# A change to a kernel

A Trainium2 kernel in raw Bass. Each change is traced through the code before it is run; then its result is given, and at the end why.

## The inputs

From the reference program:

~~~python
kernel_name = 'mk_prb_d1_jaxref_r4_4adf6a'
~~~

The reference program's inputs, by name, type and shape:

~~~text
L0_attn_x: float32 [1, 2048, 512]
L0_attn_x_q: float32 [1, 1, 512]
L0_attn_x_k: float32 [1, 1, 512]
L0_attn_x_v: float32 [1, 1, 512]
L0_attn_Wq: float32 [512, 512]
L0_attn_Wk: float32 [512, 512]
L0_attn_Wv: float32 [512, 512]
L0_attn_emb0: float32 [1, 1, 512]
L0_attn_emb1: float32 [1, 1, 512]
L0_ffn_Wr: float32 [64, 512]
L0_ffn_router_bias: float32 [64]
L0_ffn_affinity: float32 [64, 4]
L0_ffn_te_W1: float32 [256, 512]
L0_ffn_te_b1: float32 [256]
L0_ffn_te_W2: float32 [4, 256]
L0_ffn_te_b2: float32 [4]
L0_ffn_Wg: float32 [64, 512, 128]
L0_ffn_Wu: float32 [64, 512, 128]
L0_ffn_Wd: float32 [64, 128, 512]
L0_ffn_Sg: float32 [2, 512, 512]
L0_ffn_Su: float32 [2, 512, 512]
L0_ffn_Sd: float32 [2, 512, 512]
~~~

## The kernel

This version passes the check below. Parts that the changes do not touch are left out, as marked.

~~~python
from contextlib import ExitStack, contextmanager
import concourse.bass as bass
from concourse import mybir
ALU = mybir.AluOpType
# ... lines 5 to 10 stand in the diff
U32 = mybir.dt.uint32
P = 128
N = 2048
D = 512
DC = D // P
NT = N // P
CH = 512
NCH = N // CH
TPC = CH // P
H = 8
DH = D // H
VW = DH + 1
E = 64
K = 4
F = 128
NS = 8
SLOTS = NT * NS
SCORES_FREE, PROBS_FREE, SUMS_FREE, ROWS_FREE = 2, 4, 2, 2
WCOLS = DC * 2 * F + D
EPS = 1e-5
THRESHOLD = 0.001
ND = 4
assert (K * N + E * (P - 1)) // P <= SLOTS <= P
ROW_E0, ROW_E1, ROW_AFF, ROW_RB, ROW_B2 = 0, D, 2 * D, 2 * D + ND * E, 2 * D + ND * E + E
# ... lines 35 to 37 left out
def at_least(eng, sem, value):
    if not (isinstance(value, int) and value <= 0):
        eng.wait_ge(sem, value)
class Own:
    def __init__(self, eng, sem):
        self.eng, self.sem, self.base, self.n = eng, sem, 0, 0
    def mark(self, ins):
        ins.then_inc(self.sem, 1)
        self.n += 1
    def wait(self):
        self.eng.wait_ge(self.sem, self.base + self.n)
    def step(self, ins):
        self.mark(ins)
        self.wait()
    @contextmanager
    def loop(self, trips, per_trip, first=0):
# ... lines 54 to 59 left out
def slot_steps(step, loop):
    for f in range(NS + 1):
        step(0, f, 0)
    with loop(NT - 2) as i:
        for f in range(1, NS + 1):
            step(i * NS, f, i)
    for f in range(1, NS):
# ... lines 67 to 125 stand in the diff
        ident = sb("ident", [P, P])
        iota_e = sb("iota_e", [P, E])
        iota_s = sb("iota_s", [P, P], F16)
        tok_i = sb("tok_i", [P, NT])
        part_i = sb("part_i", [P, 1])
        before = sb("before", [P, P], BF16)
# ... lines 132 to 152 left out
        eid_row = sb("eid_row", [1, SLOTS], I32)
        slotf = sb("slotf", [P, K, NT])
        sloti = sb("sloti", [P, NT, K], U32)
        hii = sb("hii", [P, K, NT], I32)
        hif = sb("hif", [P, K, NT])
        lof = sb("lof", [P, K, NT])
# ... lines 159 to 168 stand in the diff
        dve_own, act_own, pool_own = sem("dve_own"), sem("act_own"), sem("pool_own")
        consts = sem("consts")
        var_eps, rstd_ok, xn_ok, xn_out = sem("var_eps"), sem("rstd_ok"), sem("xn_ok"), sem("xn_out")
        xT_ps, xT_ok, xm_ok = sem("xT_ps"), sem("xT_ok"), sem("xm_ok")
        lg_ps, h1_ps, h1_ok, h1b_ok, z_ps, z_ok, z_exp = (sem(n) for n in (
            "lg_ps", "h1_ps", "h1_ok", "h1b_ok", "z_ps", "z_ok", "z_exp"))
        lg_shift, lg_exp, onehot_ok, rank_ps, count_ps = (sem(n) for n in (
            "lg_shift", "lg_exp", "onehot_ok", "rank_ps", "count_ps"))
        pair_ok, list_ps, eid_ok, eid_ps, idx_ok, eidrow_ok, route_read = (sem(n) for n in (
# ... lines 178 to 193 stand in the diff
        block = ctx.enter_context(nc.Block())
        chunks = list(range(NCH))[::-1]
        units = [(hh, c) for hh in range(2) for c in chunks]
        pairs = [(v, p) for v, (_, c) in enumerate(units) for p in range(2 * (c + 1))]
        NU, NP = len(units), len(pairs)
        first_pair = [min(n for n, (w, _) in enumerate(pairs) if w == v) for v in range(NU)]
        def last_of(v):
            return first_pair[v] + 2 * (units[v][1] + 1)
# ... lines 202 to 204 left out
        def _(sp):
            xv = x.rearrange("(t p) d -> p t d", p=P)
            for g in range(NCH):
                sp.dma_start(xs[:, g * TPC:(g + 1) * TPC, :], xv[:, g * TPC:(g + 1) * TPC, :]).then_inc(x_in[g], 16)
            sp.dma_start(cols_sb[:, :], cols).then_inc(cols_in, 16)
            sp.dma_start(wr_sb, wr).then_inc(wr_in, 16)
            sp.dma_start(te1_sb, te1).then_inc(te_in, 16)
            sp.dma_start(te2_sb[:, :, :], te2).then_inc(te_in, 16)
            for m in range(3):
                sp.dma_start(wq_sb[:, m], wqkv[m]).then_inc(w_in[m], 16)
            sp.dma_start(rows_sb[:, :], rows.to_broadcast([P, ROW_COLS])).then_inc(rows_in, 16)
            xnv = xn_dram.rearrange("(t p) d -> p t d", p=P)
# ... lines 217 to 257 stand in the diff
                sp.dma_start(ov[:, c * TPC:(c + 1) * TPC, :], acc[:, c * TPC:(c + 1) * TPC, :]).then_inc(fin_out, 16)
            sp.wait_ge(fin_out, 16 * NCH)
        @block.gpsimd
        def _(pool):
            own = Own(pool, pool_own)
            own.mark(pool.memset(ident[:, :], 0.0))
            own.mark(pool.memset(ones_b[:, :], 1.0))
            own.mark(pool.memset(before[:, :], 1.0))
# ... lines 266 to 272 stand in the diff
            own.step(pool.iota(part_i[:, :], [[0, 1]], base=0, channel_multiplier=1, allow_small_or_imprecise_dtypes=True))
            own.step(pool.affine_select(out=ident[:, :], in_=ident[:, :], compare_op=ALU.not_equal, fill=1.0, base=0,
                                        pattern=[[-1, P]], channel_multiplier=1))
            pool.affine_select(out=before[:, :], in_=before[:, :], compare_op=ALU.is_gt, fill=0.0, base=0,
                               pattern=[[1, P]], channel_multiplier=-1).then_inc(consts, 1)
            for g in range(NCH):
# ... lines 279 to 282 left out
            for c in range(NCH):
                pool.wait_ge(xT_ok, (c + 1) * TPC)
                if c:
                    pool.wait_ge(mixed[1], c)
# ... lines 287 to 296 left out
            def gather(s, r):
                own.step(pool.tensor_copy(idx_now[:, r:r + 1], idx[:, bass.ds(s, 1)]))
                pool.nop(nofuse=True)
                pool.indirect_dma_start(out=xg[:, r, :], out_offset=None, in_=xn_dram,
                                        in_offset=bass.IndirectOffsetOnAxis(ap=idx_now[:, r:r + 1], axis=0)).then_inc(
                    xg_in[r], 16)
            pool.wait_ge(xn_out, 16 * NCH)
            pool.wait_ge(idx_ok, 1)
# ... lines 305 to 307 left out
            def step(base, f, i):
                s = base + f
                if f and (not isinstance(s, int) or s + 3 < SLOTS):
                    pool.wait_ge(gt_ps, s)
                    gather(s + 3, (f + 3) % 4)
            slot_steps(step, lambda n: own.loop(n, NS, 1))
            pool.wait_ge(y_out[0], 16 * SLOTS // 2)
            pool.wait_ge(y_out[1], 16 * SLOTS // 2)
            pool.wait_ge(sh_ps, SLOTS)
            def gather_rows(m, q):
                pool.wait_ge(combined, m * TPC + (q - 1 + ROWS_FREE))
                own.step(pool.tensor_copy(idx_now[:, q % 2 * K:q % 2 * K + K], sloti[:, bass.ds(m * -TPC + (NT - TPC + q), 1), :].rearrange("p t k -> p (t k)")))
                pool.nop(nofuse=True)
                for k in range(K):
                    pool.indirect_dma_start(
                        out=yrows[:, q % 2, k, :], out_offset=None, in_=y_dram,
                        in_offset=bass.IndirectOffsetOnAxis(ap=idx_now[:, q % 2 * K + k:q % 2 * K + k + 1], axis=0)).then_inc(
                        yrows_in[q % 2], 16)
            with own.loop(H // 2, TPC) as m:
                for v, (hh, c) in enumerate(units):
                    if v % NCH < 2:
                        gather_rows(m, 2 * hh + v % NCH)
                    for q in range(2):
                        n = first_pair[v] + 2 * c + q
                        pool.wait_ge(p_ok, m * NP + (n + 1 + SCORES_FREE))
# ... lines 333 to 340 left out
        def _(act):
            own = Own(act, act_own)
            for t in range(NT):
                act.wait_ge(xT_ps, t + 1)
                act.activation(xnT[:, :, 1 + t * P:1 + (t + 1) * P], psum[:, t % 2, :].rearrange("p (c n) -> p c n", c=DC),
                               ACT.Copy).then_inc(xT_ok, 1)
            act.wait_ge(h1_ps, 1)
            act.wait_ge(cols_in, 16)
            for j in range(2):
                g = act.activation(h1[:, j:j + 1], psum[:, 6, j:j + 1], ACT.Gelu, bias=cols_sb[:, COL_B1 + j:COL_B1 + j + 1],
                                   scale=1.0 / N)
            g.then_inc(h1_ok, 1)
            def values(c):
# ... lines 354 to 399 stand in the diff
                    o = first_column(units[v][1], p)
                    act.wait_ge(s_ps, m * NP + (n + 1))
                    act.wait_ge(pv_ps, m * NP + (n + 1))
                    act.activation(pr[:, n % 4, :, o:CH], psum[:, 2 * (n % 2):2 * (n % 2) + 2, o:CH], ACT.Exp,
                                   scale=4.0).then_inc(p_ok, 1)
        @block.tensor
        def _(pe):
            pe.wait_ge(consts, 1)
            for t in range(NT):
                pe.wait_ge(xn_ok, t + 1)
                at_least(pe, xT_ok, t - 1)
                for d in range(DC):
                    mm = pe.transpose(psum[:, t % 2, d * P:(d + 1) * P], xs[:, t, d * P:(d + 1) * P], ident[:, :])
                mm.then_inc(xT_ps, 1)
            pe.wait_ge(wr_in, 16)
            pe.wait_ge(xT_ok, NT)
            for t in range(NT):
                for d in range(DC):
                    mm = pe.matmul(psum[:, 4 + t // 8, (t % 8) * E:(t % 8 + 1) * E], xnT[:, d, 1 + t * P:1 + (t + 1) * P],
# ... lines 419 to 422 left out
            for j in range(2):
                for d in range(DC):
                    mm = pe.matmul(psum[:, 6, j:j + 1], te1_sb[:, d, j * P:(j + 1) * P], xm[:, 0, d:d + 1],
                                   start=d == 0, stop=d == DC - 1)
            mm.then_inc(h1_ps, 1)
            def project(c):
                for m in range(3):
                    pe.wait_ge(w_in[m], 16)
                    pe.wait_ge(vmixed if m == 2 else mixed[m], c + 1)
                    for n in range(DC):
# ... lines 433 to 440 left out
                        for d in range(DC):
                            if m < 2:
                                mm = pe.matmul(psum[:, u % 4, :], wq_sb[:, m, d, n * P:(n + 1) * P], mix[:, m, d, :],
                                               start=d == 0, stop=d == DC - 1)
                            else:
                                mm = pe.matmul(psum[:, u % 4, :], mix[:, 2, d, n * P:(n + 1) * P], wq_sb[:, 2, d, :],
# ... lines 447 to 450 left out
            for j in range(2):
                mm = pe.matmul(psum[:, 7, 0:ND], h1b[:, j, :], te2_sb[:, j, :], start=j == 0, stop=j == 1)
# ... lines 453 to 455 left out
            for m, w in ((0, before), (1, ones_b)):
                for b in range(2):
                    for k in range(K):
                        mm = pe.matmul(psum[:, 4 + 2 * m + b, :], w[:, :], oh[:, k, b * 8:(b + 1) * 8, :].rearrange("p t e -> p (t e)"),
                                       start=k == 0, stop=k == K - 1)
                mm.then_inc(count_ps if m else rank_ps, 1)
            project(2)
            for n in range(K * NT):
                pe.wait_ge(pair_ok, n + 1)
                mm = pe.matmul(psum[:, 4, 0:P], list_a[:, n % 4, :], list_b[:, n % 4, :], start=n == 0, stop=n == K * NT - 1)
                mm.then_inc(list_ps, 1)
            pe.wait_ge(eid_ok, 1)
            pe.matmul(psum[0:1, 6, 0:P], eid[:, :], ident[:, :], start=True, stop=True).then_inc(eid_ps, 1)
# ... lines 469 to 526 stand in the diff
                    v, p = pairs[n]
# ... lines 528 to 538 stand in the diff
                    v, p = pairs[n]
                    hh, c = units[v]
                    pe.wait_ge(p_ok, m * NP + (n + 1 + SCORES_FREE))
                    if p >= 2 * c:
# ... lines 543 to 545 left out
                    for j in range(2):
                        o = max(2 * p + j - TPC * c, 0) * P
                        mm = pe.matmul(psum[0:VW, 4 + v % 2, o:CH], vst[:, hh, 2 * p + j, :], pr[:, n % 4, j, o:CH],
                                       start=2 * p + j == 0, stop=2 * p + j == TPC * (c + 1) - 1)
                    mm.then_inc(pv_ps, 1)
                def back(v):
                    pe.wait_ge(oT_ok, m * NU + (v + 1 + SUMS_FREE))
                    pe.wait_ge(o_read, m * NU + (v + 1))
                    for t in range(TPC):
                        mm = pe.transpose(psum[:, 6 + v % 2, t * VW:(t + 1) * VW], osb[:, t * P:(t + 1) * P], ident[0:VW, 0:VW])
# ... lines 556 to 566 left out
        def _(dve):
# ... lines 568 to 586 left out
            dve.tensor_tensor(xm[:, 0, :], xm[:, 0, :], xm[:, 1, :], ALU.add).then_inc(xm_ok, 1)
            def shift_mix(m, c):
                dve.wait_ge(xx_ok, c + 1)
                if c:
                    dve.wait_ge(proj_ps, (c - 1) * 3 * DC + (m + 1) * DC)
                for d in range(DC):
                    ins = dve.scalar_tensor_tensor(mix[:, m, d], xx[:, d], cols_sb[:, m * DC + d:m * DC + d + 1],
                                                   xnT[:, d, c * CH + 1:(c + 1) * CH + 1], ALU.mult, ALU.add)
                ins.then_inc(mixed[m], 1)
            def trigger(m, c):
                for n in range(DC):
                    u = c * 3 * DC + m * DC + n
                    dve.wait_ge(proj_ps, u + 1)
                    own.mark(dve.tensor_scalar(low, psum[:, u % 4, :], THRESHOLD, 0.5, ALU.is_gt, ALU.subtract))
# ... lines 601 to 608 stand in the diff
            dve.wait_ge(h1_ok, 1)
            for j in range(2):
                ins = dve.tensor_copy(h1b[:, j, :], h1[:, j:j + 1].to_broadcast([P, P]))
            ins.then_inc(h1b_ok, 1)
# ... lines 613 to 619 left out
            dve.tensor_scalar(td[:, 8:9], td[:, 10:11], -1.0, None, ALU.mult).then_inc(z_ok, 1)
# ... lines 621 to 642 left out
            for k in range(K):
                ins = dve.tensor_tensor(oh[:, k], iota_e[:, :].unsqueeze(1).to_broadcast([P, NT, E]),
# ... lines 645 to 687 left out
            def pair(n):
# ... lines 689 to 691 left out
                dve.tensor_scalar(list_b[:, n % 4, :], iota_s[:, :], hif[:, k, t:t + 1], tok_i[:, t:t + 1],
                                  ALU.is_equal, ALU.mult).then_inc(pair_ok, 1)
# ... lines 694 to 696 left out
            for n in range(K * NT):
                pair(n)
            dve.wait_ge(list_ps, K * NT)
            dve.tensor_copy(idx[:, :], psum[:, 4, 0:P]).then_inc(idx_ok, 1)
            dve.wait_ge(eid_ps, 1)
# ... lines 702 to 744 stand in the diff
            dve.nop(nofuse=True).then_inc(o_read, SUMS_FREE)
            dve.nop(nofuse=True).then_inc(o_ps, 1)
            dve.nop(nofuse=True).then_inc(combined, ROWS_FREE)
            for c in chunks:
                dve.wait_ge(acc_in[c], 16)
            def combine(m, q):
                tile = m * -TPC + (NT - TPC + q)
                dve.wait_ge(yrows_in[q % 2], m * (16 * K * 2) + 16 * K * (q // 2 + 1))
                dst = acc[:, bass.ds(tile, 1), :].rearrange("p a d -> p (a d)")
                for k in range(K):
                    ins = dve.scalar_tensor_tensor(dst, yrows[:, q % 2, k, :], wgt[:, k, bass.ds(tile, 1)], dst, ALU.mult, ALU.add)
                    if k < K - 1:
                        own.step(ins)
                ins.then_inc(combined, 1)
                dve.wait_ge(combined, m * TPC + (q + 1 + ROWS_FREE))
            with own.loop(H // 2, NU * 2 + TPC * (K - 1)) as m:
                for v, (hh, c) in enumerate(units):
# ... lines 762 to 782 stand in the diff
        dve.tensor_scalar(xs[:, t, :], xs[:, t, :], mv[:, t, 0:1], rstd[:, t:t + 1], ALU.subtract, ALU.mult).then_inc(xn_ok, 1)
def kernel(**inputs):
    import numpy as np
    import concourse.bacc as bacc
# ... lines 787 to 819 left out
~~~

## The check

Each version is built for the chip and then run in the instruction-level simulator with its race detector on. The run must end, and the outputs must be finite and agree with the reference within bounds. A version can fail by a data race, a semaphore race, a deadlock, NaN or inf, wrong values, a read of memory that it has not written, or a refusal by the build. The simulator fills memory that was never written with NaN and refuses most reads of bytes that still belong to an earlier tile.

## Change 1, to the kernel above

~~~diff
--- before.py
+++ after.py
@@ -5,6 +5,7 @@
 ACT = mybir.ActivationFunctionType
 AX_X = mybir.AxisListType.X
 F32 = mybir.dt.float32
+F32R = mybir.dt.float32r
 BF16 = mybir.dt.bfloat16
 F16 = mybir.dt.float16
 I32 = mybir.dt.int32
@@ -67,59 +68,17 @@
         step((NT - 1) * NS, f, NT - 1)
 def build(nc, x, wqkv, cols, rows, wr, te1, te2, wshared, wexperts, out):
     with ExitStack() as ctx:
-        def sb(name, shape, dt=F32):
-            return ctx.enter_context(nc.sbuf_tensor(name, shape, dt))
+        def sb(name, shape, dt=F32, phase=ctx):
+            return phase.enter_context(nc.sbuf_tensor(name, shape, dt))
         def sem(name):
             return ctx.enter_context(nc.semaphore(name))
         xn_dram = nc.dram_tensor("xn_dram", [N, D], F32, kind="Internal").ap()
         part_dram = nc.dram_tensor("part_dram", [NT, P, D], F32, kind="Internal").ap()
         y_dram = nc.dram_tensor("y_dram", [SLOTS * P, D], F32, kind="Internal").ap()
+        q_dram = nc.dram_tensor("q_dram", [D, N], BF16, kind="Internal").ap()
+        k_dram = nc.dram_tensor("k_dram", [D, N], BF16, kind="Internal").ap()
+        v_dram = nc.dram_tensor("v_dram", [H, P, NT, VW], F32, kind="Internal").ap()
         y_slots = y_dram.rearrange("(s p) d -> s p d", p=P)
-        reg_a = sb("reg_a", [P, NS * WCOLS])
-        wq_sb = reg_a[:, 0:3 * DC * D].rearrange("p (m c n) -> p m c n", m=3, c=DC)
-        mix = reg_a[:, 3 * DC * D:6 * DC * D].rearrange("p (m c n) -> p m c n", m=3, c=DC)
-        sw = reg_a[:, :].rearrange("p (u n) -> p u n", u=NS)
-        acc = reg_a[:, 0:NT * D].rearrange("p (t d) -> p t d", t=NT)
-        yrows = reg_a[:, NT * D:NT * D + 2 * K * D].rearrange("p (b k d) -> p b k d", b=2, k=K)
-        reg_b = sb("reg_b", [P, NT * D])
-        xs = reg_b[:, :].rearrange("p (t d) -> p t d", t=NT)
-        lg = reg_b[:, 0:1024].rearrange("p (t e) -> p t e", t=NT)
-        lb = reg_b[:, 1024:2048].rearrange("p (t e) -> p t e", t=NT)
-        ex = reg_b[:, 2048:3072].rearrange("p (t e) -> p t e", t=NT)
-        pos = reg_b[:, 3072:4096].rearrange("p (t e) -> p t e", t=NT)
-        prod = reg_b[:, 4096:5120].rearrange("p (t e) -> p t e", t=NT)
-        oh = reg_b[:, 5120:7168].bitcast(BF16).rearrange("p (k t e) -> p k t e", k=K, t=NT)
-        cum = reg_b[:, 7168:8192].rearrange("p (t e) -> p t e", t=NT)
-        ew = reg_b[:, 0:4 * WCOLS].rearrange("p (r n) -> p r n", r=4)
-        xg = reg_b[:, 4 * WCOLS:4 * WCOLS + 4 * D].rearrange("p (r d) -> p r d", r=4)
-        reg_c = sb("reg_c", [P, 4608])
-        xx = reg_c[:, 0:DC * CH].rearrange("p (c n) -> p c n", c=DC)
-        low = reg_c[:, 2048:2304].bitcast(BF16)
-        high = reg_c[:, 2304:2560].bitcast(BF16)
-        te1_sb = reg_c[:, 2560:3584].rearrange("p (c n) -> p c n", c=DC)
-        wr_sb = reg_c[:, 3584:3840].rearrange("p (c n) -> p c n", c=DC)
-        h1b = reg_c[:, 3840:4096].rearrange("p (j n) -> p j n", j=2)
-        list_a = reg_c[:, 4096:4352].bitcast(F16).rearrange("p (r n) -> p r n", r=4)
-        list_b = reg_c[:, 4352:4608].bitcast(F16).rearrange("p (r n) -> p r n", r=4)
-        xgT = reg_c[:, 0:1024].rearrange("p (b c n) -> p b c n", b=2, c=DC)
-        xst = reg_c[:, 1024:1536].rearrange("p (c n) -> p c n", c=DC)
-        sg = reg_c[:, 1536:1792].rearrange("p (u n) -> p u n", u=2)
-        hb = reg_c[:, 1792:2048].rearrange("p (u n) -> p u n", u=2)
-        hT = reg_c[:, 2048:2304].rearrange("p (u n) -> p u n", u=2)
-        ysb = reg_c[:, 2304:3328].rearrange("p (b n) -> p b n", b=2)
-        psh = reg_c[:, 3328:3840]
-        xt = reg_c[:, 3840:4352]
-        pr = reg_c[:, 0:4096].rearrange("p (r j n) -> p r j n", r=4, j=2)
-        xo = reg_c[:, 4096:4352].rearrange("p (t d) -> p t d", t=TPC)
-        rden = reg_c[:, 4352:4356]
-        XW = N + 8
-        xnT_t = sb("xnT", [P, DC * XW])
-        xnT = xnT_t[:, :].rearrange("p (c n) -> p c n", c=DC)
-        keys = xnT_t[:, 0:N].bitcast(BF16).rearrange("p (h n) -> p h n", h=2)
-        vst = xnT_t[:, N:N + 2 * NT * VW].rearrange("p (h t v) -> p h t v", h=2, t=NT)
-        osb = xnT_t[0:VW, N + 2 * NT * VW:N + 2 * NT * VW + CH]
-        bits = [sb("qbits", [P, DC, N], BF16), sb("kbits", [P, DC, N], BF16)]
-        vals = sb("vals", [P, NT, H * VW])
         rows_sb = sb("rows_sb", [P, ROW_COLS])
         cols_sb = sb("cols_sb", [P, COL_COLS])
         te2_sb = sb("te2_sb", [P, 2, ND])
@@ -159,10 +118,65 @@
         idx = sb("idx", [P, SLOTS], U32)
         idx_now = sb("idx_now", [P, 2 * K], U32)
         psum = ctx.enter_context(nc.psum_tensor("psum", [P, 8, CH], F32))
+        with ExitStack() as front:
+            reg_b = sb("reg_b", [P, NT * D], phase=front)
+            reg_c = sb("reg_c", [P, 4608], phase=front)
+            XW = N + 8
+            xnT = sb("xnT", [P, DC, XW], phase=front)
+            reg_a = sb("reg_a", [P, 6 * DC * D], phase=front)
+            bits = [sb("qbits", [P, DC, N], BF16, front), sb("kbits", [P, DC, N], BF16, front)]
+            vals = sb("vals", [P, H, NT, VW], phase=front)
+        wq_sb = reg_a[:, 0:3 * DC * D].rearrange("p (m c n) -> p m c n", m=3, c=DC)
+        mix = reg_a[:, 3 * DC * D:6 * DC * D].rearrange("p (m c n) -> p m c n", m=3, c=DC)
+        xs = reg_b[:, :].rearrange("p (t d) -> p t d", t=NT)
+        lg = reg_b[:, 0:1024].rearrange("p (t e) -> p t e", t=NT)
+        lb = reg_b[:, 1024:2048].rearrange("p (t e) -> p t e", t=NT)
+        ex = reg_b[:, 2048:3072].rearrange("p (t e) -> p t e", t=NT)
+        pos = reg_b[:, 3072:4096].rearrange("p (t e) -> p t e", t=NT)
+        prod = reg_b[:, 4096:5120].rearrange("p (t e) -> p t e", t=NT)
+        oh = reg_b[:, 5120:7168].bitcast(BF16).rearrange("p (k t e) -> p k t e", k=K, t=NT)
+        cum = reg_b[:, 7168:8192].rearrange("p (t e) -> p t e", t=NT)
+        xx = reg_c[:, 0:DC * CH].rearrange("p (c n) -> p c n", c=DC)
+        low = reg_c[:, 2048:2304].bitcast(BF16)
+        high = reg_c[:, 2304:2560].bitcast(BF16)
+        te1_sb = reg_c[:, 2560:3584].rearrange("p (c n) -> p c n", c=DC)
+        wr_sb = reg_c[:, 3584:3840].rearrange("p (c n) -> p c n", c=DC)
+        h1b = reg_c[:, 3840:4096].rearrange("p (j n) -> p j n", j=2)
+        list_a = reg_c[:, 4096:4352].bitcast(F16).rearrange("p (r n) -> p r n", r=4)
+        list_b = reg_c[:, 4352:4608].bitcast(F16).rearrange("p (r n) -> p r n", r=4)
+        with ExitStack() as middle:
+            sraw = sb("sraw", [P, 2 * WCOLS + 16], phase=middle)
+            eraw = sb("eraw", [P, 4, WCOLS], phase=middle)
+            xg = sb("xg", [P, 4, D], phase=middle)
+            ew_r = [sb(f"ew_r{b}", [P, 2, WCOLS], F32R, middle) for b in range(2)]
+            xT_r = sb("xT_r", [P, 2, 2, DC, P], F32R, middle)
+            xst_r = sb("xst_r", [P, 2, DC, P], F32R, middle)
+            xtile = sb("xtile", [P, D], phase=middle)
+            h_r = sb("h_r", [P, 2, 2, P], F32R, middle)
+            hb = sb("hb", [P, 2, F], phase=middle)
+            sg = sb("sg", [P, 2, F], phase=middle)
+            ysb = sb("ysb", [P, 2, D], phase=middle)
+            psh = sb("psh", [P, D], phase=middle)
+            xt = sb("xt", [P, D], phase=middle)
+            sw_r = sb("sw_r", [P, NS, 2, WCOLS], F32R, middle)
+        with ExitStack() as end:
+            keys = sb("keys", [DH, 2, N], BF16, end)
+            queries = sb("queries", [DH, 2, N], BF16, end)
+            vst = sb("vst", [P, 2, NT, VW], phase=end)
+            osb_t = sb("osb", [VW, CH], phase=end)
+            xo = sb("xo", [P, TPC, DH], phase=end)
+            rden = sb("rden", [P, TPC], phase=end)
+            pr = sb("pr", [P, 4, 2, CH], phase=end)
+            acc = sb("acc", [P, NT, D], phase=end)
+            yrows = sb("yrows", [P, 2, K, D], phase=end)
+        osb = osb_t[:, :]
         def gate_up(w, c):
             return w[:, c * 2 * F:(c + 1) * 2 * F]
         def down(w):
             return w[:, DC * 2 * F:WCOLS]
+        UP, DOWN, ALL = slice(0, DC * 2 * F), slice(DC * 2 * F, WCOLS), slice(0, WCOLS)
+        def as_f32(ap):
+            return ap.bitcast(F32)
         x_in = [sem(f"x_in{g}") for g in range(NCH)]
         rows_in, cols_in, te_in, wr_in = sem("rows_in"), sem("cols_in"), sem("te_in"), sem("wr_in")
         w_in = [sem(f"w_in{m}") for m in range(3)]
@@ -178,16 +192,21 @@
             "pair_ok", "list_ps", "eid_ok", "eid_ps", "idx_ok", "eidrow_ok", "route_read"))
         xx_ok, mixed, vmixed = sem("xx_ok"), [sem("mixed_q"), sem("mixed_k")], sem("vmixed")
         proj_ps, bits_read, v_read = sem("proj_ps"), sem("bits_read"), sem("v_read")
-        sw_in = [sem(f"sw_in{f}") for f in range(NS)]
+        sw_in = [sem(f"sw_in{b}") for b in range(2)]
         ew_in = [sem(f"ew_in{r}") for r in range(4)]
         xg_in = [sem(f"xg_in{r}") for r in range(4)]
-        gt_ps, xgT_ok, stage_ok = sem("gt_ps"), sem("xgT_ok"), sem("stage_ok")
-        gu_ps, silu_ok, h_ok, hT_ps, hT_ok = ([sem(f"{n}_moe"), sem(f"{n}_shared")] for n in (
-            "gu_ps", "silu_ok", "h_ok", "hT_ps", "hT_ok"))
+        bits_ok, bits_out, v_out = sem("bits_ok"), sem("bits_out"), sem("v_out")
+        xtile_in, st_ps, gt_ps = sem("xtile_in"), sem("st_ps"), sem("gt_ps")
+        x_high, x_low, st_high, st_low = sem("x_high"), sem("x_low"), sem("st_high"), sem("st_low")
+        eup_high, eup_low, edn_high, edn_low = sem("eup_high"), sem("eup_low"), sem("edn_high"), sem("edn_low")
+        sw_high, sw_low = sem("sw_high"), sem("sw_low")
+        gu_ps, silu_ok, h_ok, hT_ps, hT_high, hT_low = ([sem(f"{n}_moe"), sem(f"{n}_shared")] for n in (
+            "gu_ps", "silu_ok", "h_ok", "hT_ps", "hT_high", "hT_low"))
         y_ps, y_ok, y_out = sem("y_ps"), sem("y_ok"), [sem("y_out0"), sem("y_out1")]
         sh_ps, part_ok, part_out, xt_in = sem("sh_ps"), sem("part_ok"), sem("part_out"), sem("xt_in")
         sh_read = sem("sh_read")
-        staged, acc_in, combined = sem("staged"), [sem(f"acc_in{c}") for c in range(NCH)], sem("combined")
+        head_in = [sem("head_in0"), sem("head_in1")]
+        acc_in, combined = [sem(f"acc_in{c}") for c in range(NCH)], sem("combined")
         yrows_in = [sem("yrows_in0"), sem("yrows_in1")]
         s_ps, p_ok, masked, pv_ps, oT_ok, o_ps, o_read, unit_ok, fin_out = (sem(n) for n in (
             "s_ps", "p_ok", "masked", "pv_ps", "oT_ok", "o_ps", "o_read", "unit_ok", "fin_out"))
@@ -217,41 +236,82 @@
             for g in range(NCH):
                 sp.wait_ge(xn_ok, (g + 1) * TPC)
                 sp.dma_start(xnv[:, g * TPC:(g + 1) * TPC, :], xs[:, g * TPC:(g + 1) * TPC, :]).then_inc(xn_out, 16)
-            def load_expert(s, slot_in_ring):
+            def load_expert(s, r):
                 e = sp.value_load(eid_row[0:1, bass.ds(s, 1)], min_val=0, max_val=E - 1)
-                sp.dma_start(ew[:, slot_in_ring, :], wexperts[bass.ds(e, 1)].rearrange("a p n -> p (a n)")).then_inc(
-                    ew_in[slot_in_ring], 16)
+                sp.dma_start(eraw[:, r, :], wexperts[bass.ds(e, 1)].rearrange("a p n -> p (a n)")).then_inc(ew_in[r], 16)
+            def load_shared(u):
+                sp.dma_start(sraw[:, u % 2 * WCOLS:(u % 2 + 1) * WCOLS], wshared[u]).then_inc(sw_in[u % 2], 16)
+            def store_chunk(c):
+                t = slice(c * CH, (c + 1) * CH)
+                sp.wait_ge(bits_ok, (c + 1) * 2 * DC)
+                for m, d in ((0, q_dram), (1, k_dram)):
+                    sp.dma_start(d.rearrange("(c p) n -> p c n", p=P)[:, :, t], bits[m][:, :, t]).then_inc(bits_out, 16)
+                sp.wait_ge(v_read, (c + 1) * TPC)
+                sp.wait_ge(consts, 1)
+                sp.dma_start(v_dram.rearrange("h p t v -> p h t v")[:, :, c * TPC:(c + 1) * TPC],
+                             vals[:, :, c * TPC:(c + 1) * TPC]).then_inc(v_out, 16)
+            for c in range(NCH - 1):
+                store_chunk(c)
             sp.wait_ge(eidrow_ok, 1)
             sp.wait_ge(route_read, 1)
+            sp.wait_ge(vmixed, NCH)
             for s in range(4):
                 load_expert(s, s)
+            for u in range(2):
+                load_shared(u)
+            sp.dma_start(xtile[:, :], xn_dram[0:P, :]).then_inc(xtile_in, 16)
+            store_chunk(NCH - 1)
             sp.wait_ge(proj_ps, NCH * 3 * DC)
-            for f in range(NS):
-                sp.dma_start(sw[:, f, :], wshared[f]).then_inc(sw_in[f], 16)
-            sp.dma_start(xt, x[0:P, :]).then_inc(xt_in, 16)
+            sp.dma_start(xt[:, :], x[0:P, :]).then_inc(xt_in, 16)
             def step(base, f, i):
                 s = base + f
                 if f == 0:
                     return
+                if isinstance(s, int) and s < NS - 1:
+                    sp.wait_ge(sw_low, s + 1)
+                    load_shared(s + 1)
                 sp.wait_ge(y_ok, s)
                 sp.dma_start(y_slots[bass.ds(s - 1, 1)].rearrange("a p d -> p (a d)"), ysb[:, (f - 1) % 2, :]).then_inc(
                     y_out[(f - 1) % 2], 16)
                 if not isinstance(s, int) or s + 3 < SLOTS:
+                    sp.wait_ge(edn_low, s)
                     load_expert(s + 3, (f + 3) % 4)
+                if f == 2 and not (isinstance(i, int) and i == NT - 1):
+                    sp.wait_ge(st_ps, i + 1)
+                    sp.dma_start(xtile[:, :], xn_dram[bass.ds((i + 1) * P, P), :]).then_inc(xtile_in, 16)
                 if f == NS:
                     sp.wait_ge(part_ok, i + 1)
-                    sp.dma_start(part_dram[bass.ds(i, 1)].rearrange("a p d -> p (a d)"), psh).then_inc(part_out, 16)
-                    sp.dma_start(xt, x[bass.ds((i + 1) * P, P), :]).then_inc(xt_in, 16)
+                    sp.dma_start(part_dram[bass.ds(i, 1)].rearrange("a p d -> p (a d)"), psh[:, :]).then_inc(part_out, 16)
+                    sp.dma_start(xt[:, :], x[bass.ds((i + 1) * P, P), :]).then_inc(xt_in, 16)
             slot_steps(step, lambda n: sp.Fori(1, 1 + n))
+            sp.wait_ge(edn_low, SLOTS)
+            sp.wait_ge(eup_low, SLOTS)
+            sp.wait_ge(bits_out, 16 * 2 * NCH)
+            sp.wait_ge(v_out, 16 * NCH)
+            def load_head(m, hh):
+                h = m * 2 + hh
+                for dst, d in ((queries, q_dram), (keys, k_dram)):
+                    sp.dma_start(dst[:, hh, :], d.rearrange("(h r) n -> h r n", r=DH)[bass.ds(h, 1)].rearrange(
+                        "a r n -> r (a n)")).then_inc(head_in[hh], 16)
+                sp.dma_start(vst[:, hh].rearrange("p t v -> p (t v)"), v_dram[bass.ds(h, 1)].rearrange(
+                    "a p t v -> p (a t v)")).then_inc(head_in[hh], 16)
+            load_head(0, 0)
+            load_head(0, 1)
             sp.wait_ge(y_ok, SLOTS)
             sp.dma_start(y_slots[SLOTS - 1], ysb[:, (SLOTS - 1) % 2, :]).then_inc(y_out[(SLOTS - 1) % 2], 16)
             sp.wait_ge(part_ok, NT)
-            sp.dma_start(part_dram[NT - 1], psh).then_inc(part_out, 16)
+            sp.dma_start(part_dram[NT - 1], psh[:, :]).then_inc(part_out, 16)
             sp.wait_ge(part_out, 16 * NT)
+            sp.wait_ge(y_out[0], 16 * SLOTS // 2)
+            sp.wait_ge(y_out[1], 16 * SLOTS // 2)
             sp.wait_ge(sh_ps, SLOTS)
             for c in chunks:
                 sp.dma_start(acc[:, c * TPC:(c + 1) * TPC, :],
                              part_dram[c * TPC:(c + 1) * TPC].rearrange("t p d -> p t d")).then_inc(acc_in[c], 16)
+            with sp.Fori(0, H // 2 - 1) as m:
+                for hh in range(2):
+                    sp.wait_ge(pv_ps, m * NP + (last_of(NCH * hh + NCH - 1) + PROBS_FREE))
+                    load_head(m + 1, hh)
             ov = out.rearrange("(t p) d -> p t d", p=P)
             for n, c in enumerate(chunks):
                 sp.wait_ge(unit_ok, (H // 2) * NU - NCH + n + 1)
@@ -266,7 +326,7 @@
             own.mark(pool.memset(mhalf[:, :], -0.5))
             own.mark(pool.memset(xnT[:, :, 0:1], 0.0))
             own.mark(pool.memset(ones_e[:, :], 1.0))
-            own.mark(pool.memset(vals[:, :, :].rearrange("p t (h v) -> p (t h) v", h=H)[:, :, DH:VW], 1.0))
+            own.mark(pool.memset(vals[:, :, :, :].rearrange("p h t v -> p (h t) v")[:, :, DH:VW], 1.0))
             own.mark(pool.iota(iota_e[:, :], [[1, E]], base=0, channel_multiplier=0, allow_small_or_imprecise_dtypes=True))
             own.mark(pool.iota(iota_s[:, :], [[1, P]], base=0, channel_multiplier=0, allow_small_or_imprecise_dtypes=True))
             own.mark(pool.iota(tok_i[:, :], [[P, NT]], base=0, channel_multiplier=1, allow_small_or_imprecise_dtypes=True))
@@ -354,46 +414,80 @@
                 for t in range(TPC):
                     u = c * 3 * DC + 2 * DC + t
                     act.wait_ge(proj_ps, u + 1)
-                    act.activation(vals[:, c * TPC + t, :].rearrange("p (h v) -> p h v", h=H)[:, :, 0:DH],
+                    act.activation(vals[:, :, c * TPC + t, 0:DH],
                                    psum[:, u % 4, :].rearrange("p (h v) -> p h v", h=H), ACT.Sigmoid).then_inc(v_read, 1)
             values(0)
             act.wait_ge(z_ok, 1)
             act.activation(td[:, 4:8], td[:, 0:4], ACT.Exp, bias=td[:, 8:9], accum_out=td[:, 9:10]).then_inc(z_exp, 1)
             act.wait_ge(lg_shift, 1)
             act.activation(ex, ex, ACT.Exp).then_inc(lg_exp, 1)
-            for c in range(1, NCH):
+            for c in range(1, NCH - 1):
                 values(c)
-            def tokens(s, f):
+            def expert_high(s, f, cols, done, used):
+                act.wait_ge(ew_in[f % 4], 16 * (s // 4 + 1) if isinstance(s, int) else (s - f % 4) * 4 + 16)
+                at_least(act, used, s - 1)
+                act.activation(ew_r[f % 2][:, 0, cols], eraw[:, f % 4, cols], ACT.Copy).then_inc(done, 1)
+            def shared_high(u):
+                act.wait_ge(sw_in[u % 2], 16 * (u // 2 + 1))
+                if u == 2:
+                    act.wait_ge(bits_out, 16 * 2 * NCH)
+                    act.wait_ge(v_out, 16 * NCH)
+                act.activation(sw_r[:, u, 0], sraw[:, u % 2 * WCOLS:(u % 2 + 1) * WCOLS], ACT.Copy).then_inc(sw_high, 1)
+            def tokens_high(s, f):
                 act.wait_ge(gt_ps, s + 1)
                 at_least(act, gu_ps[0], s - 1)
-                act.activation(xgT[:, f % 2], psum[:, 0, :].rearrange("p (c n) -> p c n", c=DC), ACT.Copy).then_inc(xgT_ok, 1)
-            def stage(i):
-                act.activation(xst, xnT[:, :, bass.ds(i * P + 1, P)], ACT.Copy).then_inc(stage_ok, 1)
+                act.activation(xT_r[:, f % 2, 0], psum[:, 0, :].rearrange("p (c n) -> p c n", c=DC), ACT.Copy).then_inc(x_high, 1)
+            def tile_high(i):
+                act.wait_ge(st_ps, i + 1)
+                act.activation(xst_r[:, 0], psum[:, 0, :].rearrange("p (c n) -> p c n", c=DC), ACT.Copy).then_inc(st_high, 1)
             def silu(kind, s):
                 act.wait_ge(gu_ps[kind], s + 1)
                 at_least(act, h_ok[kind], s)
                 act.activation(sg[:, kind], psum[:, 1 + kind, 0:F], ACT.Silu).then_inc(silu_ok[kind], 1)
+            def hidden_high(kind, s):
+                act.wait_ge(hT_ps[kind], s + 1)
+                at_least(act, y_ps if kind == 0 else sh_ps, s)
+                act.activation(h_r[:, kind, 0], psum[:, 3 + kind, 0:P], ACT.Copy).then_inc(hT_high[kind], 1)
             def rows_out(y, f):
                 act.wait_ge(y_ps, y + 1)
                 at_least(act, y_out[f % 2], 16 * (y // 2) if isinstance(y, int) else (y - f % 2) * 8)
                 act.activation(ysb[:, f % 2], psum[:, 5 + f % 2, :], ACT.Copy).then_inc(y_ok, 1)
-            stage(0)
-            tokens(0, 0)
+            act.wait_ge(idx_ok, 1)
+            act.wait_ge(mixed[1], NCH)
+            act.wait_ge(vmixed, NCH)
+            expert_high(0, 0, UP, eup_high, gu_ps[0])
+            expert_high(0, 0, DOWN, edn_high, y_ps)
+            values(NCH - 1)
+            act.wait_ge(proj_ps, NCH * 3 * DC)
+            shared_high(0)
+            tile_high(0)
+            tokens_high(0, 0)
             def step(base, f, i):
                 s = base + f
+                more = not isinstance(s, int) or s + 1 < SLOTS
+                if more:
+                    expert_high(s + 1, f + 1, UP, eup_high, gu_ps[0])
                 silu(0, s)
                 if f:
+                    hidden_high(1, s - 1)
+                if more:
+                    tokens_high(s + 1, f + 1)
+                if f:
                     rows_out(s - 1, f - 1)
-                if not isinstance(s, int) or s + 1 < SLOTS:
-                    tokens(s + 1, f + 1)
+                if more:
+                    expert_high(s + 1, f + 1, DOWN, edn_high, y_ps)
+                if isinstance(s, int) and s + 1 < NS:
+                    shared_high(s + 1)
                 silu(1, s)
-                if f == NS - 1 and not (isinstance(i, int) and i == NT - 1):
-                    stage(i + 1)
+                hidden_high(0, s)
+                if f == NS - 1 and more:
+                    tile_high(i + 1)
             slot_steps(step, lambda n: act.Fori(1, 1 + n))
+            hidden_high(1, SLOTS - 1)
             rows_out(SLOTS - 1, SLOTS - 1)
-            act.wait_ge(y_out[0], 16 * SLOTS // 2)
-            act.wait_ge(y_out[1], 16 * SLOTS // 2)
-            act.wait_ge(part_out, 16 * NT)
+            act.wait_ge(edn_low, SLOTS)
+            act.wait_ge(eup_low, SLOTS)
+            act.wait_ge(gt_ps, SLOTS)
             act.nop(nofuse=True).then_inc(p_ok, SCORES_FREE)
             with act.Fori(0, H // 2) as m:
                 for n, (v, p) in enumerate(pairs):
@@ -469,58 +563,81 @@
             project(3)
             def transpose_tokens(s, f):
                 pe.wait_ge(xg_in[f % 4], 16 * (s // 4 + 1) if isinstance(s, int) else (s - f % 4) * 4 + 16)
-                at_least(pe, xgT_ok, s)
+                at_least(pe, x_low, s)
                 for d in range(DC):
                     mm = pe.transpose(psum[:, 0, d * P:(d + 1) * P], xg[:, f % 4, d * P:(d + 1) * P], ident[:, :])
                 mm.then_inc(gt_ps, 1)
+            def transpose_tile(i, slots):
+                pe.wait_ge(xtile_in, i * 16 + 16)
+                at_least(pe, x_low, slots)
+                for d in range(DC):
+                    mm = pe.transpose(psum[:, 0, d * P:(d + 1) * P], xtile[:, d * P:(d + 1) * P], ident[:, :])
+                mm.then_inc(st_ps, 1)
+            def in_parts(dst, lhs, rhs, first, last):
+                for n, (a, b) in enumerate(((1, 0), (0, 1), (0, 0))):
+                    mm = pe.matmul(dst, lhs[a], rhs[b], start=first and n == 0, stop=last and n == 2)
+                return mm
             def up(kind, s, lhs, w):
                 at_least(pe, h_ok[kind], s)
                 for d in range(DC):
-                    mm = pe.matmul(psum[:, 1 + kind, 0:2 * F], lhs[:, d, :], gate_up(w, d), start=d == 0, stop=d == DC - 1)
+                    mm = in_parts(psum[:, 1 + kind, 0:2 * F], [lhs[:, a, d, :] for a in range(2)],
+                                  [gate_up(w[:, b], d) for b in range(2)], d == 0, d == DC - 1)
                 mm.then_inc(gu_ps[kind], 1)
             def transpose_hidden(kind, s):
                 pe.wait_ge(h_ok[kind], s + 1)
-                at_least(pe, hT_ok[kind], s)
+                at_least(pe, hT_low[kind], s)
                 pe.transpose(psum[:, 3 + kind, 0:P], hb[:, kind, :], ident[:, :]).then_inc(hT_ps[kind], 1)
             def down_expert(y, f):
-                pe.wait_ge(hT_ok[0], y + 1)
+                pe.wait_ge(edn_low, y + 1)
+                pe.wait_ge(hT_low[0], y + 1)
                 at_least(pe, y_ok, y - 1)
-                pe.matmul(psum[:, 5 + f % 2, :], hT[:, 0, :], down(ew[:, f % 4]), start=True, stop=True).then_inc(y_ps, 1)
+                w = ew_r[f % 2]
+                in_parts(psum[:, 5 + f % 2, :], [h_r[:, 0, a, :] for a in range(2)], [down(w[:, b]) for b in range(2)],
+                         True, True).then_inc(y_ps, 1)
             def down_shared(y, f, tile):
-                pe.wait_ge(hT_ok[1], y + 1)
+                pe.wait_ge(hT_low[1], y + 1)
                 u = f % NS
                 if u == 0:
                     at_least(pe, sh_read, tile)
-                pe.matmul(psum[:, 7, :], hT[:, 1, :], down(sw[:, u]), start=u == 0, stop=u == NS - 1).then_inc(sh_ps, 1)
+                in_parts(psum[:, 7, :], [h_r[:, 1, a, :] for a in range(2)], [down(sw_r[:, u, b]) for b in range(2)],
+                         u == 0, u == NS - 1).then_inc(sh_ps, 1)
             pe.wait_ge(idx_ok, 1)
             pe.wait_ge(eidrow_ok, 1)
             pe.wait_ge(bits_read, NCH * 2 * DC)
             pe.wait_ge(v_read, NT)
+            transpose_tile(0, 0)
+            pe.wait_ge(st_low, 1)
             transpose_tokens(0, 0)
             def step(base, f, i):
                 s = base + f
-                pe.wait_ge(xgT_ok, s + 1)
-                pe.wait_ge(ew_in[f % 4], 16 * (s // 4 + 1) if isinstance(s, int) else (s - f % 4) * 4 + 16)
-                up(0, s, xgT[:, f % 2], ew[:, f % 4])
+                pe.wait_ge(x_low, s + 1)
+                pe.wait_ge(eup_low, s + 1)
+                up(0, s, xT_r[:, f % 2], ew_r[f % 2])
                 if f:
                     down_expert(s - 1, f - 1)
                     transpose_hidden(1, s - 1)
-                if not isinstance(s, int) or s + 1 < SLOTS:
-                    transpose_tokens(s + 1, f + 1)
                 u = f % NS
                 tile = i if f < NS else i + 1
                 if u == 0:
-                    pe.wait_ge(stage_ok, tile + 1)
-                pe.wait_ge(sw_in[u], 16)
-                up(1, s, xst, sw[:, u])
+                    pe.wait_ge(st_low, tile + 1)
+                if not isinstance(s, int) or s + 1 < SLOTS:
+                    transpose_tokens(s + 1, f + 1)
+                if isinstance(s, int) and s < NS:
+                    pe.wait_ge(sw_low, s + 1)
+                up(1, s, xst_r, sw_r[:, u])
                 if f:
                     down_shared(s - 1, f - 1, i)
                 transpose_hidden(0, s)
+                if f == NS - 1 and (not isinstance(s, int) or s + 1 < SLOTS):
+                    transpose_tile(i + 1, s + 2)
             slot_steps(step, lambda n: pe.Fori(1, 1 + n))
             down_expert(SLOTS - 1, SLOTS - 1)
             transpose_hidden(1, SLOTS - 1)
             down_shared(SLOTS - 1, SLOTS - 1, NT - 1)
-            pe.wait_ge(xgT_ok, SLOTS)
+            pe.wait_ge(x_low, SLOTS)
+            pe.wait_ge(h_ok[0], SLOTS)
+            pe.wait_ge(h_ok[1], SLOTS)
+            pe.wait_ge(hT_low[0], SLOTS)
             pe.nop(nofuse=True).then_inc(pv_ps, PROBS_FREE)
             with pe.Fori(0, H // 2) as m:
                 def scores(n):
@@ -528,11 +645,11 @@
                     hh, c = units[v]
                     o = first_column(c, p)
                     if n == first_pair[v] and v % NCH == 0:
-                        pe.wait_ge(staged, m * 2 + (hh + 1))
+                        pe.wait_ge(head_in[hh], m * 48 + 48)
                     pe.wait_ge(p_ok, m * NP + (n + 1))
                     for j in range(2):
                         mm = pe.matmul(psum[:, 2 * (n % 2) + j, o:CH], keys[:, hh, (2 * p + j) * P:(2 * p + j + 1) * P],
-                                       bits[0][:, :, c * CH + o:(c + 1) * CH][:, bass.ds(m, 1), :].rearrange("p a n -> p (a n)"),
+                                       queries[:, hh, c * CH + o:(c + 1) * CH],
                                        start=True, stop=True)
                     mm.then_inc(s_ps, 1)
                 def weighted(n):
@@ -601,8 +718,9 @@
                     dve.tensor_scalar(high, psum[:, u % 4, :], -THRESHOLD, 0.5, ALU.is_ge, ALU.subtract).then_inc(bits_read, 1)
                     dve.wait_ge(bits_read, c * 2 * DC + m * DC + n + 1)
                     own.wait()
-                    own.step(dve.tensor_tensor_scan(bits[m][:, n, c * CH:(c + 1) * CH], high, low,
-                                                    bits[m][:, n, c * CH - 1:c * CH] if c else -0.5, ALU.min, ALU.max))
+                    dve.tensor_tensor_scan(bits[m][:, n, c * CH:(c + 1) * CH], high, low,
+                                           bits[m][:, n, c * CH - 1:c * CH] if c else -0.5, ALU.min, ALU.max).then_inc(bits_ok, 1)
+                    dve.wait_ge(bits_ok, c * 2 * DC + m * DC + n + 1)
             dve.wait_ge(cols_in, 16)
             shift_mix(0, 0)
             shift_mix(1, 0)
@@ -702,43 +820,64 @@
             dve.tensor_copy(eid_row[:, :], psum[0:1, 6, 0:P]).then_inc(eidrow_ok, 1)
             for m in range(2):
                 trigger(m, 3)
+            def expert_low(s, f, cols, high, done):
+                dve.wait_ge(high, s + 1)
+                dve.tensor_tensor(ew_r[f % 2][:, 1, cols], eraw[:, f % 4, cols], as_f32(ew_r[f % 2][:, 0, cols]),
+                                  ALU.subtract).then_inc(done, 1)
+            def shared_low(u):
+                dve.wait_ge(sw_high, u + 1)
+                dve.tensor_tensor(sw_r[:, u, 1], sraw[:, u % 2 * WCOLS:(u % 2 + 1) * WCOLS], as_f32(sw_r[:, u, 0]),
+                                  ALU.subtract).then_inc(sw_low, 1)
+            def tokens_low(s, f):
+                dve.wait_ge(x_high, s + 1)
+                dve.tensor_tensor(xT_r[:, f % 2, 1], psum[:, 0, :].rearrange("p (c n) -> p c n", c=DC),
+                                  as_f32(xT_r[:, f % 2, 0]), ALU.subtract).then_inc(x_low, 1)
+            def tile_low(i):
+                dve.wait_ge(st_high, i + 1)
+                dve.tensor_tensor(xst_r[:, 1], psum[:, 0, :].rearrange("p (c n) -> p c n", c=DC), as_f32(xst_r[:, 0]),
+                                  ALU.subtract).then_inc(st_low, 1)
             def hidden(kind, s):
                 dve.wait_ge(silu_ok[kind], s + 1)
                 at_least(dve, hT_ps[kind], s)
                 dve.tensor_tensor(hb[:, kind], psum[:, 1 + kind, F:2 * F], sg[:, kind], ALU.mult).then_inc(h_ok[kind], 1)
-            def hidden_T(kind, s):
-                dve.wait_ge(hT_ps[kind], s + 1)
-                at_least(dve, y_ps if kind == 0 else sh_ps, s)
-                dve.tensor_copy(hT[:, kind], psum[:, 3 + kind, 0:P]).then_inc(hT_ok[kind], 1)
+            def hidden_low(kind, s):
+                dve.wait_ge(hT_high[kind], s + 1)
+                dve.tensor_tensor(h_r[:, kind, 1], psum[:, 3 + kind, 0:P], as_f32(h_r[:, kind, 0]),
+                                  ALU.subtract).then_inc(hT_low[kind], 1)
             def shared_out(i):
                 dve.wait_ge(sh_ps, (i + 1) * NS)
                 dve.wait_ge(xt_in, 16 * (i + 1))
                 at_least(dve, part_out, 16 * i)
-                dve.tensor_tensor(psh, psum[:, 7, :], xt, ALU.add).then_inc(sh_read, 1)
+                dve.tensor_tensor(psh[:, :], psum[:, 7, :], xt[:, :], ALU.add).then_inc(sh_read, 1)
                 dve.wait_ge(sh_read, i + 1)
-                dve.tensor_tensor(psh, psh, rows_sb[:, ROW_E0:ROW_E0 + D], ALU.add).then_inc(part_ok, 1)
+                dve.tensor_tensor(psh[:, :], psh[:, :], rows_sb[:, ROW_E0:ROW_E0 + D], ALU.add).then_inc(part_ok, 1)
+            expert_low(0, 0, UP, eup_high, eup_low)
+            expert_low(0, 0, DOWN, edn_high, edn_low)
+            shared_low(0)
+            tile_low(0)
+            tokens_low(0, 0)
             def step(base, f, i):
                 s = base + f
+                more = not isinstance(s, int) or s + 1 < SLOTS
+                if more:
+                    expert_low(s + 1, f + 1, UP, eup_high, eup_low)
                 hidden(0, s)
                 if f:
-                    hidden_T(1, s - 1)
+                    hidden_low(1, s - 1)
+                if more:
+                    tokens_low(s + 1, f + 1)
+                    expert_low(s + 1, f + 1, DOWN, edn_high, edn_low)
+                if isinstance(s, int) and s + 1 < NS:
+                    shared_low(s + 1)
                 hidden(1, s)
                 if f == NS:
                     shared_out(i)
-                hidden_T(0, s)
+                hidden_low(0, s)
+                if f == NS - 1 and more:
+                    tile_low(i + 1)
             slot_steps(step, lambda n: dve.Fori(1, 1 + n))
-            hidden_T(1, SLOTS - 1)
+            hidden_low(1, SLOTS - 1)
             shared_out(NT - 1)
-            dve.wait_ge(gu_ps[1], SLOTS)
-            dve.wait_ge(stage_ok, NT)
-            for hh in range(2):
-                dve.memset(keys[DH - DH * hh:2 * DH - DH * hh, hh, :].bitcast(U32), 0)
-            def stage(m, hh):
-                rows_ = slice(DH * hh, DH * hh + DH)
-                dve.tensor_copy(keys[rows_, hh, :], bits[1][rows_, bass.ds(m, 1), :].rearrange("p a n -> p (a n)"))
-                dve.tensor_copy(vst[:, hh], vals[:, :, bass.ds(m * (2 * VW) + hh * VW, VW)]).then_inc(staged, 1)
-            stage(0, 0)
-            stage(0, 1)
             own.step(dve.tensor_tensor(rows_sb[:, ROW_E1:ROW_E1 + D], rows_sb[:, ROW_E1:ROW_E1 + D],
                                        rows_sb[:, ROW_E0:ROW_E0 + D], ALU.subtract))
             dve.nop(nofuse=True).then_inc(oT_ok, SUMS_FREE)
@@ -762,21 +901,19 @@
                     dve.wait_ge(pv_ps, m * NP + (last_of(v) + PROBS_FREE))
                     dve.wait_ge(o_ps, m * NU + (v + 1))
                     dve.tensor_copy(osb, psum[0:VW, 4 + v % 2, :]).then_inc(oT_ok, 1)
-                    if v % NCH == NCH - 1:
-                        stage((m + 1) % (H // 2), hh)
                     if v % NCH in (1, 2):
                         dve.wait_ge(unit_ok, m * NU + v)
                         combine(m, 2 * hh + v % NCH - 1)
                     dve.wait_ge(o_ps, m * NU + (v + 2))
                     o = psum[:, 6 + v % 2, 0:TPC * VW].rearrange("p (t v) -> p t v", v=VW)
-                    own.step(dve.reciprocal(rden, o[:, :, DH]))
-                    dve.tensor_tensor(xo, o[:, :, 0:DH], rden.unsqueeze(2).to_broadcast([P, TPC, DH]), ALU.mult).then_inc(o_read, 1)
+                    own.step(dve.reciprocal(rden[:, :], o[:, :, DH]))
+                    dve.tensor_tensor(xo[:, :, :], o[:, :, 0:DH], rden[:, :].unsqueeze(2).to_broadcast([P, TPC, DH]), ALU.mult).then_inc(o_read, 1)
                     dve.wait_ge(o_read, m * NU + (v + 1 + SUMS_FREE))
                     own.step(dve.tensor_tensor(
-                        xo, xo, rows_sb[:, bass.ds(m * (2 * DH) + (ROW_E1 + hh * DH), DH)].unsqueeze(1).to_broadcast([P, TPC, DH]),
+                        xo[:, :, :], xo[:, :, :], rows_sb[:, bass.ds(m * (2 * DH) + (ROW_E1 + hh * DH), DH)].unsqueeze(1).to_broadcast([P, TPC, DH]),
                         ALU.mult))
                     dst = acc[:, c * TPC:(c + 1) * TPC, bass.ds(m * (2 * DH) + hh * DH, DH)]
-                    dve.tensor_tensor(dst, dst, xo, ALU.add).then_inc(unit_ok, 1)
+                    dve.tensor_tensor(dst, dst, xo[:, :, :], ALU.add).then_inc(unit_ok, 1)
 def normalise(dve, g, rstd_ok, xn_ok, xs, mv, rstd):
     dve.wait_ge(rstd_ok, g + 1)
     for t in range(g * TPC, (g + 1) * TPC):
~~~

### Trace

1. Hunks in order.
   - `F32R` is added. `sb` takes a `phase`, and three DRAM stores (`q_dram`, `k_dram`, `v_dram`) appear.
   - The views on `reg_a/b/c` become three phases that reuse one address range: `front`, `middle`, `end`.
   - Semaphores: `stage_ok`, `xgT_ok`, `hT_ok` and `staged` go. `bits_ok`, `bits_out`, `v_out`, `xtile_in`, `st_*`, `x_high/low`, `eup_*`, `edn_*`, `sw_high/low`, `hT_high/low` and `head_in` come.
   - sp: `store_chunk`, `load_shared`, xtile loads, `load_head`.
   - Pool: only the `vals` memset view changes.
   - ACT writes the high F32R parts and DVE the low parts. The final ACT waits on `y_out` and `part_out` are removed.
   - PE: three products per matmul, `transpose_tile`, new end waits. DVE: `stage` is removed.

2. Space, per partition, relative to the common base of the phases. Front: reg_b 32768, reg_c 18432, xnT 32896, reg_a 49152, bits 32768, vals 33280, total 199296. The old kernel kept the same six sizes. Middle totals 194624 and end 93344. Growth is nil, so space closes.

3. Addresses in allocation order.
   - Front: reg_b 0, reg_c 32768, xnT 51200, reg_a 84096, qbits 133248, kbits 149632, vals 166016.
   - Middle: sraw 0, eraw 12352, xg 36928, ew_r 45120 and 57408, xT_r 69696, xst_r 77888, xtile 81984, h_r 84032, hb 86080, sg 87104, ysb 88128, psh 92224 to 94272, xt 94272, sw_r 96320.
   - End: keys 0, queries 8192, vst 16384, osb 24704, xo 26752, rden 27776, pr 27808, acc 44192, yrows 76960 to 93344.

4. Does the F32R split hold? ACT writes part 0, and DVE writes part 1 as raw minus part 0 after `high >= s+1`. The PE takes (1,0),(0,1),(0,0) with start only on the first and stop only on the last, so each group is one chain. `gate_up` gives 256 columns and `down` 512, each within a bank.

5. Slots of `ew_r[f % 2]`. For s=2, ACT waits `gu_ps[0] >= 1`, so up(0) has finished; DOWN waits `y_ps >= 1`. In the loop, s and f keep the same residue, because each base is a multiple of 8. The eraw reload s+3 goes to slot (s-1)%4 after `edn_low >= s`. At s=127, `more` is false. This ring closes.

6. PSUM bank 0. Tokens s+1 wait `x_low >= s+1`. The tile at f=7 waits `x_low >= s+2`, so tokens s+1 have been read. At f=8, u=0, the PE waits `st_low >= i+2` before the next token transposes, so the tile has been read. For i=0: `xtile_in >= 32`, and sp issues that load at f=2 after `st_ps >= 1`. Closed.

7. Can the shared prologue deadlock? sp at step s (1 to 6) waits `sw_low >= s+1`, which DVE reaches in step s-1. It then loads u=s+1, which ACT needs late in step s. `bits_out` and `v_out` for u=2 come from `store_chunk(3)`, issued before the steps. That store needs `v_read >= 16`, from `values(3)`, after `expert_high(0)`, whose load sp issued earlier. No cycle.

8. sw_r against front: u=0..2 end at 133184, inside reg_a, after `proj_ps >= 48`. u=3 reaches qbits, after ACT's waits at u=2. Closed. ew_r[0] over the lists and the start of xnT follows `idx_ok`, `mixed[1]` and `vmixed` on ACT. Closed.

9. xg against front. xg row 1 is 38976 to 41024 and row 2 is 41024 to 43072. `low` is 40960 to 41984 and `high` 41984 to 43008. `trigger(m, 3)` writes and reads both after `eidrow_ok`. Pool's prologue waits `xn_out` and `idx_ok`, both met earlier. The first loop gather is slot 4 (f=1), so slots 0 to 3 are gathered in lines 305 to 307, which are left out; `bits_ok` is new and cannot be awaited there. Whether an older semaphore there covers the triggers cannot be read. Previously xg lay in reg_b, away from `low`. This is an open, serious suspicion.

10. End phase against middle. keys, queries and vst lie over sraw and eraw; sp waits `edn_low` and `eup_low >= 128`, which closes those. pr reaches 44192, over xg; ACT waits `gt_ps >= 128`. acc waits `part_out`, `y_out` and `sh_ps` on sp. Each of these closes.

11. yrows, 76960 to 93344, against psh, 92224 to 94272. Row [1, 3] of yrows is 91296 to 93344, so 1120 bytes are shared with psh. Writer: `gather_rows(0, 1)` on Pool. Reader: sp's last `sp.dma_start(part_dram[NT - 1], psh[:, :])`. What orders them?

12. Pool waits `y_out[0]` and `y_out[1]` at 1024 each and `sh_ps >= 128`. sp issues the psh store after the last y store and counts it on `part_out`, which Pool does not await in the printed lines. The Trainium skill's DMA page says that two DMAs through the same engine are not ordered, so `y_out` of the earlier y store does not tell that the later psh store has landed.

13. Does `combined` carry the order? q=1 needs `combined >= 2`, which DVE's nop with `ROWS_FREE` = 2 supplies. That nop precedes the waits on `acc_in`, so it does not follow `part_out`. It does follow `shared_out(15)`, so only DVE's write of psh is ordered.

14. Does attention carry it? Pool reaches v=1 after masking unit 0, with p_ok for n=6 and 7. Those pairs need `s_ps`, `pv_ps` and `head_in[0] >= 48`, and sp issues those loads before the psh store. `back(0)`, which waits DVE's `oT_ok` and hence `acc_in`, is not needed for p_ok of unit 0. ACT's removed `part_out` wait used to hold the whole of attention behind that store. No chain remains. If the allocator ran downward, the overlap would move to yrows row [0, 0], gathered still earlier.

15. Weighing. Step 14 leaves an SBUF read by one DMA and a write by another without ordering on every schedule, though attention time separates them in practice. Step 9 adds a likely second unordered pair, met earlier. No deadlock, bounds or build fault was found. The forecast is a data race from reuse of addresses across phases.

Verdict before the run: it fails with a data race (chance of passing: 17 in 100).

### Result

The version failed with a data race.

~~~text
RaceCondition: Single-core race (core 0)
WRITE(reg_c) without proper synchronization with prior op WRITE(xg) that updates xg_in1 to 16, but this WRITE only waited on xg_in1 >= 0. The prior op is SDMA packets on SWDGE queue 0 (qPoolDynamic) engines 0,1,2,3,4,5,6,7,8,9,10,11,12,13,14,15 (#1 on engine 0).
Prior Instruction I-797 :  PL DMACopy out=[dt.float32@xg_set+512:[[2048, 128], [1, 512]]] in=[dt.float32@xn_dram_set:[[512, 2048], [1, 512]], dt.uint32@idx_now_set+1:[[8, 128], [1, 1]], R[Pool_last_index_795]] queue=qPoolDynamic mode=Copy oob_is_err=True cce_op=AluOpType.bypass single_packet=False ant_dge_precooked=False  update:S[xg_in1]+=16
Current Instruction I-5189 : DVE TensorScalarPtr wait:S[proj_ps]>=37 out=[dt.bfloat16@reg_c_set+4096:[[9216, 128], [1, 512]]] in=[dt.float32@psum_set:[[4096, 128], [1, 512]], 0.001, 0.5] op0=AluOpType.is_gt reverse0=False op1=AluOpType.subtract reverse1=False apply_transpose=False is_tensor_scalar_addr=False is_scalar_tensor_tensor=False is_tensor_tensor_scan=False negate_second_output=False  update:S[dve_own]++1
~~~

## Trying a fix

Step 9 found it: `I-797` fills `xg` row 1, and `I-5189`, waiting `proj_ps` >= 37, writes `low` at `reg_c` byte 8192. Pool must await all 32 `bits_ok` before its first gather. Steps 11 to 14 hold too; Pool must await `part_out` before `yrows`.

~~~diff
--- before.py
+++ after.py
@@ -363,4 +363,5 @@
             pool.wait_ge(xn_out, 16 * NCH)
             pool.wait_ge(idx_ok, 1)
+            pool.wait_ge(bits_ok, NCH * 2 * DC)
             pool.wait_ge(route_read, 1)
             for s in range(4):
@@ -374,4 +375,5 @@
             pool.wait_ge(y_out[0], 16 * SLOTS // 2)
             pool.wait_ge(y_out[1], 16 * SLOTS // 2)
+            pool.wait_ge(part_out, 16 * NT)
             pool.wait_ge(sh_ps, SLOTS)
             def gather_rows(m, q):
~~~

The 32nd `bits_ok` comes from the last scan, which follows every write and read of `low` and `high`. `project(3)` needs Pool through `vmixed` and, for `mixed`, through `xx_ok`, both already issued, so no cycle forms. `part_out` reaches 256 on sp without Pool, and then the last read of `psh` has landed. Both counts are final values. The remaining risk is another overlap between phases, hidden by the early stop, or one resting on left-out lines. Chance of passing: 77 in 100.

The patched version passed the check.

The pass confirms that ordering the prologue gathers after the scans removes the reported race; the patched version was not run on a chip. It cures the fault. "Pool must await all 32 `bits_ok` before its first gather" is too strong: rows 0 and 3 of `xg` miss `low` and `high`, and their overlap with the triggers is given up. Pool's `vmixed` rests on left-out lines. "`part_out` reaches 256 on sp without Pool" is true only of what Pool does after that wait: the slots that feed `part_out` need Pool's earlier gathers, which are issued before it. Neither wait was tested alone.

## Why change 1 failed

A buffer laid over older scratch may be written only after the scratch's last use, and the completion of the gather's DMA is seen through its semaphore. Before the change `xg` lay in `reg_b`, so no shared bytes called for an order against the triggers. A chip would be harmed: the DMA and DVE write the same bytes with no semaphore between them, so either can clobber the other's data.

The trace in hindsight. Step 9 found the cause, with bytes that recount correctly. It rested partly on lines left out of the Pool prologue; the message settles that nothing there ordered the two writes. Step 15 ranked this pair as likely and met earlier, which was right.

The second pair, `yrows` against the last `psh` store in steps 11 to 14, was never brought to a message. The patched version adds `pool.wait_ge(part_out, 16 * NT)`, which orders it; the pass does not show that the check would have reported it.

To carry over. When buffers from separate regions are re-laid as phases over one address range, compute each new buffer's bytes and check that the first write to each of them, by a DMA included, is ordered after the last use of every older buffer under it.
